# Splitting q and k into high and low parts for the attention scores: GpSimd now writes the low parts where the matmuls read them, with a zero-padded low-k operand

A Trainium2 kernel in raw Bass, reviewed for correctness before it was run.

## The reference

~~~python
import numpy as np
import jax
import jax.numpy as jnp
def _softmax(x, axis=-1):
    return jax.nn.softmax(x, axis=axis)
def _gelu(x):
    return jax.nn.gelu(x, approximate=True)
def _silu(x):
    return jax.nn.silu(x)
def _sigmoid(x):
    return jax.nn.sigmoid(x)
def _layernorm(x, axis=-1, eps=1e-05):
    m = jnp.mean(x, axis=axis, keepdims=True)
    v = jnp.var(x, axis=axis, keepdims=True)
    return (x - m) / jnp.sqrt(v + eps)
def _scatter_add(tgt, idx, src, axis=0):
    return tgt.at[idx].add(src)
def _segment_sum(src, seg, n):
    return jax.ops.segment_sum(src, seg, n)
kernel_name = 'mk_cond_seq_d2_seqx_r8_b1f871'
def setup_inputs(seed: int=0):
    np.random.seed(seed)
    _w = jnp.asarray
    def _rec_inputs():
        import jax
        import jax.numpy as jnp
        _rk = jax.random.key(seed)
        x = 7.22e-05 + 1 * jax.random.normal(jax.random.fold_in(_rk, 1), (2, 512, 128), jnp.float32)
        _lenS = 512 - jax.random.randint(jax.random.fold_in(_rk, 7), (2,), 0, max(1, 512 // 4) + 1, jnp.int32)
        _lenS2 = 512 - jax.random.randint(jax.random.fold_in(_rk, 8), (2,), 0, max(1, 512 // 4) + 1, jnp.int32)
        cond_1024 = 0.0061147 + 1.02565 * jax.random.normal(jax.random.fold_in(_rk, 11), (2, 128), jnp.float32)
        return (x, cond_1024)
    x, cond_1024 = _rec_inputs()
    def _L0_cond_setup():
        import jax, jax.numpy as jnp
        import numpy as np
        DIM = 128
        MLP_RATIO = 4
        EPS = 1e-06
        def rmsnorm(x, w):
            return x * jax.lax.rsqrt(jnp.mean(x * x, axis=-1, keepdims=True) + EPS) * w
        def film(x, cond, w, b):
            ss = cond @ w + b
            scale, shift = jnp.split(ss, 2, axis=-1)
            return x * (1.0 + scale[:, None, :]) + shift[:, None, :]
        key = jax.random.key(seed)
        ks = jax.random.split(key, 16)
        B, N, D = (4, 256, DIM)
        H = D * MLP_RATIO
        s = lambda fan_in: 1.0 / np.sqrt(fan_in)
        return {'x': jax.random.normal(ks[0], (B, N, D), jnp.float32), 'cond': jax.random.normal(ks[1], (B, D), jnp.float32), 'norm1_w': jnp.ones((D,), jnp.float32), 'film1_w': jax.random.normal(ks[2], (D, 2 * D), jnp.float32) * s(D), 'film1_b': jnp.zeros((2 * D,), jnp.float32), 'q_w': jax.random.normal(ks[3], (D, D), jnp.float32) * s(D), 'q_b': jnp.zeros((D,), jnp.float32), 'k_w': jax.random.normal(ks[4], (D, D), jnp.float32) * s(D), 'k_b': jnp.zeros((D,), jnp.float32), 'v_w': jax.random.normal(ks[5], (D, D), jnp.float32) * s(D), 'v_b': jnp.zeros((D,), jnp.float32), 'proj_w': jax.random.normal(ks[6], (D, D), jnp.float32) * s(D), 'proj_b': jnp.zeros((D,), jnp.float32), 'norm2_w': jnp.ones((D,), jnp.float32), 'film2_w': jax.random.normal(ks[7], (D, 2 * D), jnp.float32) * s(D), 'film2_b': jnp.zeros((2 * D,), jnp.float32), 'mlp_w1': jax.random.normal(ks[8], (D, H), jnp.float32) * s(D), 'mlp_b1': jnp.zeros((H,), jnp.float32), 'mlp_w2': jax.random.normal(ks[9], (H, D), jnp.float32) * s(H), 'mlp_b2': jnp.zeros((D,), jnp.float32)}
    _L0_cond_all = _L0_cond_setup()
    _L0_cond_in = {k: v for k, v in _L0_cond_all.items() if k in ('norm1_w', 'film1_w', 'film1_b', 'q_w', 'q_b', 'k_w', 'k_b', 'v_w', 'v_b', 'proj_w', 'proj_b', 'norm2_w', 'film2_w', 'film2_b', 'mlp_w1', 'mlp_b1', 'mlp_w2', 'mlp_b2')}
    del _L0_cond_all
    def _L1_cond_setup():
        import jax, jax.numpy as jnp
        import numpy as np
        B, N, D = (2, 256, 128)
        H, HD = (16, 64)
        E, DD = (8, 512)
        EPS = 1e-05
        def _ln(x, g, b):
            m = jnp.mean(x, axis=-1, keepdims=True)
            v = jnp.var(x, axis=-1, keepdims=True)
            return (x - m) * jax.lax.rsqrt(v + EPS) * g + b
        key = jax.random.key(seed)
        ks = jax.random.split(key, 16)
        s = 0.02
        return {'x': jax.random.normal(ks[0], (B, N, D), jnp.float32), 't': jax.random.normal(ks[1], (B, 1, D), jnp.float32), 'W_ada': jax.random.normal(ks[2], (D, D), jnp.float32) * s, 'b_ada': jnp.zeros((D,), jnp.float32), 'ln1_g': jnp.ones((D,), jnp.float32), 'ln1_b': jnp.zeros((D,), jnp.float32), 'Wqkv': jax.random.normal(ks[3], (3 * H * HD, D), jnp.float32) * s, 'qn_g': jnp.ones((HD,), jnp.float32), 'qn_b': jnp.zeros((HD,), jnp.float32), 'kn_g': jnp.ones((HD,), jnp.float32), 'kn_b': jnp.zeros((HD,), jnp.float32), 'Wout': jax.random.normal(ks[4], (D, H * HD), jnp.float32) * s, 'mlp_g': jnp.ones((D,), jnp.float32), 'mlp_b': jnp.zeros((D,), jnp.float32), 'Wgate': jax.random.normal(ks[5], (E, D), jnp.float32) * s, 'fc1s': jax.random.normal(ks[6], (E, DD, D), jnp.float32) * s, 'b1s': jnp.zeros((E, DD), jnp.float32), 'fc2s': jax.random.normal(ks[7], (E, D, DD), jnp.float32) * s, 'b2s': jnp.zeros((E, D), jnp.float32)}
    _L1_cond_all = _L1_cond_setup()
    _L1_cond_in = {k: v for k, v in _L1_cond_all.items() if k in ('W_ada', 'b_ada', 'ln1_g', 'ln1_b', 'Wqkv', 'qn_g', 'qn_b', 'kn_g', 'kn_b', 'Wout', 'mlp_g', 'mlp_b', 'Wgate', 'fc1s', 'b1s', 'fc2s', 'b2s')}
    del _L1_cond_all
    return {'x': x, 'cond_1024': cond_1024, 'L0_cond_norm1_w': _L0_cond_in['norm1_w'], 'L0_cond_film1_w': _L0_cond_in['film1_w'], 'L0_cond_film1_b': _L0_cond_in['film1_b'], 'L0_cond_q_w': _L0_cond_in['q_w'], 'L0_cond_q_b': _L0_cond_in['q_b'], 'L0_cond_k_w': _L0_cond_in['k_w'], 'L0_cond_k_b': _L0_cond_in['k_b'], 'L0_cond_v_w': _L0_cond_in['v_w'], 'L0_cond_v_b': _L0_cond_in['v_b'], 'L0_cond_proj_w': _L0_cond_in['proj_w'], 'L0_cond_proj_b': _L0_cond_in['proj_b'], 'L0_cond_norm2_w': _L0_cond_in['norm2_w'], 'L0_cond_film2_w': _L0_cond_in['film2_w'], 'L0_cond_film2_b': _L0_cond_in['film2_b'], 'L0_cond_mlp_w1': _L0_cond_in['mlp_w1'], 'L0_cond_mlp_b1': _L0_cond_in['mlp_b1'], 'L0_cond_mlp_w2': _L0_cond_in['mlp_w2'], 'L0_cond_mlp_b2': _L0_cond_in['mlp_b2'], 'L1_cond_W_ada': _L1_cond_in['W_ada'], 'L1_cond_b_ada': _L1_cond_in['b_ada'], 'L1_cond_ln1_g': _L1_cond_in['ln1_g'], 'L1_cond_ln1_b': _L1_cond_in['ln1_b'], 'L1_cond_Wqkv': _L1_cond_in['Wqkv'], 'L1_cond_qn_g': _L1_cond_in['qn_g'], 'L1_cond_qn_b': _L1_cond_in['qn_b'], 'L1_cond_kn_g': _L1_cond_in['kn_g'], 'L1_cond_kn_b': _L1_cond_in['kn_b'], 'L1_cond_Wout': _L1_cond_in['Wout'], 'L1_cond_mlp_g': _L1_cond_in['mlp_g'], 'L1_cond_mlp_b': _L1_cond_in['mlp_b'], 'L1_cond_Wgate': _L1_cond_in['Wgate'], 'L1_cond_fc1s': _L1_cond_in['fc1s'], 'L1_cond_b1s': _L1_cond_in['b1s'], 'L1_cond_fc2s': _L1_cond_in['fc2s'], 'L1_cond_b2s': _L1_cond_in['b2s']}
def reference(x, cond_1024, L0_cond_norm1_w, L0_cond_film1_w, L0_cond_film1_b, L0_cond_q_w, L0_cond_q_b, L0_cond_k_w, L0_cond_k_b, L0_cond_v_w, L0_cond_v_b, L0_cond_proj_w, L0_cond_proj_b, L0_cond_norm2_w, L0_cond_film2_w, L0_cond_film2_b, L0_cond_mlp_w1, L0_cond_mlp_b1, L0_cond_mlp_w2, L0_cond_mlp_b2, L1_cond_W_ada, L1_cond_b_ada, L1_cond_ln1_g, L1_cond_ln1_b, L1_cond_Wqkv, L1_cond_qn_g, L1_cond_qn_b, L1_cond_kn_g, L1_cond_kn_b, L1_cond_Wout, L1_cond_mlp_g, L1_cond_mlp_b, L1_cond_Wgate, L1_cond_fc1s, L1_cond_b1s, L1_cond_fc2s, L1_cond_b2s):
    import jax
    import jax.numpy as jnp
    def _L0_cond_ref(x, cond, norm1_w, film1_w, film1_b, q_w, q_b, k_w, k_b, v_w, v_b, proj_w, proj_b, norm2_w, film2_w, film2_b, mlp_w1, mlp_b1, mlp_w2, mlp_b2):
        import jax, jax.numpy as jnp
        import numpy as np
        DIM = 128
        MLP_RATIO = 4
        EPS = 1e-06
        def rmsnorm(x, w):
            return x * jax.lax.rsqrt(jnp.mean(x * x, axis=-1, keepdims=True) + EPS) * w
        def film(x, cond, w, b):
            ss = cond @ w + b
            scale, shift = jnp.split(ss, 2, axis=-1)
            return x * (1.0 + scale[:, None, :]) + shift[:, None, :]
        B, N, D = x.shape
        x_in = x
        h = film(rmsnorm(x, norm1_w), cond, film1_w, film1_b)
        Q = h @ q_w + q_b
        K = h @ k_w + k_b
        V = h @ v_w + v_b
        scores = jnp.einsum('bnd,bmd->bnm', Q, K) * D ** (-0.5)
        attn = jax.nn.softmax(scores, axis=-1)
        out = jnp.einsum('bnm,bmd->bnd', attn, V)
        x = x_in + (out @ proj_w + proj_b)
        x_in = x
        h = film(rmsnorm(x, norm2_w), cond, film2_w, film2_b)
        h = jax.nn.gelu(h @ mlp_w1 + mlp_b1, approximate=False) @ mlp_w2 + mlp_b2
        return x_in + h
    def _L1_cond_ref(x, t, W_ada, b_ada, ln1_g, ln1_b, Wqkv, qn_g, qn_b, kn_g, kn_b, Wout, mlp_g, mlp_b, Wgate, fc1s, b1s, fc2s, b2s):
        import jax, jax.numpy as jnp
        import numpy as np
        B, N, D = (2, 256, 128)
        H, HD = (16, 64)
        E, DD = (8, 512)
        EPS = 1e-05
        def _ln(x, g, b):
            m = jnp.mean(x, axis=-1, keepdims=True)
            v = jnp.var(x, axis=-1, keepdims=True)
            return (x - m) * jax.lax.rsqrt(v + EPS) * g + b
        b, n, d = x.shape
        shift = jax.nn.silu(t) @ W_ada.T + b_ada
        h = _ln(x, ln1_g, ln1_b) + shift
        qkv = (h @ Wqkv.T).reshape(b, n, 3, H, HD)
        q = _ln(qkv[:, :, 0].transpose(0, 2, 1, 3), qn_g, qn_b)
        k = _ln(qkv[:, :, 1].transpose(0, 2, 1, 3), kn_g, kn_b)
        v = qkv[:, :, 2].transpose(0, 2, 1, 3)
        scores = jnp.einsum('bhnd,bhmd->bhnm', q, k) / jnp.sqrt(jnp.float32(HD))
        attn = jax.nn.softmax(scores, axis=-1)
        o = jnp.einsum('bhnm,bhmd->bhnd', attn, v)
        o = o.transpose(0, 2, 1, 3).reshape(b, n, H * HD)
        x = x + o @ Wout.T
        tok = x.reshape(-1, d)
        bs = tok.shape[0]
        gate = jax.nn.softmax(tok @ Wgate.T, axis=-1)
        k_cap = bs // E
        vals, idx = jax.lax.top_k(gate.T, k_cap)
        idx_flat = idx.T.reshape(-1)
        w = vals.T
        g = _ln(tok[idx_flat], mlp_g, mlp_b).reshape(k_cap, E, d)
        y = jnp.einsum('ked,ehd->keh', g, fc1s) + b1s
        y = jax.nn.gelu(y, approximate=True)
        y = jnp.einsum('keh,edh->ked', y, fc2s) + b2s
        y = y * w[..., None]
        tok = tok.at[idx_flat].add(y.reshape(-1, d))
        return tok.reshape(x.shape)
    x = _L0_cond_ref(x, cond_1024, L0_cond_norm1_w, L0_cond_film1_w, L0_cond_film1_b, L0_cond_q_w, L0_cond_q_b, L0_cond_k_w, L0_cond_k_b, L0_cond_v_w, L0_cond_v_b, L0_cond_proj_w, L0_cond_proj_b, L0_cond_norm2_w, L0_cond_film2_w, L0_cond_film2_b, L0_cond_mlp_w1, L0_cond_mlp_b1, L0_cond_mlp_w2, L0_cond_mlp_b2)
    x = _L1_cond_ref(x, cond_1024[:, None, :], L1_cond_W_ada, L1_cond_b_ada, L1_cond_ln1_g, L1_cond_ln1_b, L1_cond_Wqkv, L1_cond_qn_g, L1_cond_qn_b, L1_cond_kn_g, L1_cond_kn_b, L1_cond_Wout, L1_cond_mlp_g, L1_cond_mlp_b, L1_cond_Wgate, L1_cond_fc1s, L1_cond_b1s, L1_cond_fc2s, L1_cond_b2s)
    return x
_drawn_inputs = setup_inputs
def setup_inputs(seed=0):
    import zlib
    import numpy as np
    out = dict(_drawn_inputs(seed))
    spreads = {'L0_cond_norm1_w': (1.0, 0.2),
     'L0_cond_film1_b': (0.0, 0.1),
     'L0_cond_q_b': (0.0, 0.1),
     'L0_cond_k_b': (0.0, 0.8),
     'L0_cond_v_b': (0.0, 0.1),
     'L0_cond_proj_b': (0.0, 0.1),
     'L0_cond_norm2_w': (1.0, 0.2),
     'L0_cond_film2_b': (0.0, 0.1),
     'L0_cond_mlp_b1': (0.0, 0.1),
     'L0_cond_mlp_b2': (0.0, 0.1),
     'L1_cond_b_ada': (0.0, 0.8),
     'L1_cond_ln1_g': (1.0, 0.6),
     'L1_cond_ln1_b': (0.0, 0.8),
     'L1_cond_qn_g': (1.0, 0.6),
     'L1_cond_qn_b': (0.0, 0.8),
     'L1_cond_kn_g': (1.0, 0.6),
     'L1_cond_kn_b': (0.0, 0.8),
     'L1_cond_mlp_g': (1.0, 0.6),
     'L1_cond_mlp_b': (0.0, 0.8),
     'L1_cond_b1s': (0.0, 0.8),
     'L1_cond_b2s': (0.0, 0.797)}
    factors = {'L1_cond_W_ada': 5.964, 'L1_cond_Wgate': 4.989, 'L1_cond_fc1s': 8.0, 'L1_cond_fc2s': 8.0}
    for name, (base, spread) in spreads.items():
        noise = np.random.default_rng([zlib.crc32(name.encode()), seed]).standard_normal(out[name].shape)
        drawn = base * np.exp(spread * noise) if base else spread * noise
        out[name] = jnp.asarray(drawn.astype(out[name].dtype))
    for name, factor in factors.items():
        out[name] = (out[name] * factor).astype(out[name].dtype)
    return out
~~~

## The kernel before

This version passed the check below.

Parts that the change does not touch are left out, as marked.

~~~python
from contextlib import ExitStack
import concourse.bass as bass
from concourse import mybir
P = 128
F32 = mybir.dt.float32
F32R = mybir.dt.float32r
BF16 = mybir.dt.bfloat16
I32 = mybir.dt.int32
ALU = mybir.AluOpType
ACT = mybir.ActivationFunctionType
AX = mybir.AxisListType.X
BYTES = {F32: 4, F32R: 4, BF16: 2, I32: 4}
ROWS = {}
for _name, _n in (("cond", 2), ("norm1_w", 1), ("film1_b", 2), ("q_b", 1), ("k_b", 1), ("norm2_w", 1),
                  ("film2_b", 2), ("mlp_b1", 4), ("b_ada", 1), ("ln1_g", 1), ("ln1_b", 1), ("kq_g", 1),
                  ("kq_b", 1), ("mlp_g", 1), ("mlp_b", 1), ("b1s", 32)):
    ROWS[_name] = (sum(n for _, n in ROWS.values()), _n)
NROWS = sum(n for _, n in ROWS.values())
EARLY = ROWS["norm2_w"][0]
def wait(eng, semaphore, value):
    if isinstance(value, int) and value <= 0:
        return
# ... lines 23 to 25 left out
def film_attention_then_expert_choice(
# ... lines 27 to 30 left out
    B, N, D = x.shape
    TOK = B * N
    TC = TOK // P
    NC = N // P
    HD = qn_g.shape[0]
    H = Wqkv.shape[0] // 3 // HD
    WC = Wqkv.shape[0] // P
    KC = H * HD // P
    HID = mlp_w1.shape[1]
    HC = HID // P
    E, DD, _ = fc1s.shape
    CAP = TOK // E
    DC = DD // P
    UNITS = H * B
    PER = 4
    STEPS = UNITS // PER
    EPS0, EPS1 = 1e-6, 1e-5
    BITS = 30
    DIGIT = 3
    CANDS = (1 << DIGIT) - 1
    DIGITS = BITS // DIGIT
    NOWHERE = 255.0
    assert D == P and CAP == P and B == 2 and NC == 4 and HD == 64 and HC == DC == 4 and E == 8
    ctx = ExitStack()
    with ctx:
# ... lines 56 to 65 left out
        def sem(name):
            return ctx.enter_context(nc.semaphore(name))
        pair0 = ctx.enter_context(nc.psum_tensor("pair0", [P, 2, 512], F32))
        bank = [pair0[:, 0, :], pair0[:, 1, :]]
        bank += [ctx.enter_context(nc.psum_tensor(f"bank{i}", [P, 512], F32)) for i in range(2, 6)]
        pair = ctx.enter_context(nc.psum_tensor("pair", [P, 2, 512], F32))
# ... lines 72 to 118 left out
        wada = early("wada", [P, D])
        wada_T = early("wada_T", [P, D])
        wgate = early("wgate", [E, D])
        vb0 = early("vb0", [P, D])
        pb0 = early("pb0", [P, D])
        mb0 = early("mb0", [P, D])
        wout = early("wout", [P, H * HD])
        w_all = early("w_all", [P, H, 2 * HD + D])
        wmean = early("wmean", [P, H, 2])
        experts = Area(fc_start)
        fc1_raw = experts("fc1_raw", [P, E, DC, D])
        fc2_raw = experts("fc2_raw", [P, E, DD])
        fc1_T = experts("fc1_T", [P, E, DD])
        fc2_T = experts("fc2_T", [P, E, DC, D])
        b2_all = experts("b2_all", [P, E, D])
        loop = Area(max(early.at, experts.at))
        wqkv_raw = Area(loop.at)("wqkv_raw", [P, WC, D])
        w_start = loop.at
        w_hi = loop("w_hi", [P, H, 2 * HD + D], F32R)
        w_lo = loop("w_lo", [P, H, 2 * HD + D], F32R)
        loop2_start = loop.at
        qk_sq = loop("qk_sq", [P, NC, 2, HD])
        qk_ss = loop("qk_ss", [P, NC, 2])
        qk_ms = loop("qk_ms", [P, NC, 2])
        qk_rstd = loop("qk_rstd", [P, NC, 2])
        qk_n = loop("qk_n", [P, 2, NC, 2, HD])
        v_new = loop("v_new", [P, 2, NC, D])
        v_s = loop("v_s", [P, PER, NC, D])
        kq32 = loop("kq32", [P, 2, N // 2])
        q_s = loop("q_s", [P, 2, 2, N], F32R)
        k_s = loop("k_s", [P, 2, 2, N], F32R)
        lows = loop("lows", [P, 2, 2, N], F32R)
        negmax = loop("negmax", [P, 4])
        probs = loop("probs", [P, 2, N])
        probs_T = loop("probs_T", [P, 2, NC, P])
        row_sum = loop("row_sum", [P, 2, NC])
        o_rec = loop("o_rec", [P, NC])
        moe = Area(loop2_start)
        moe2 = Area(w_start)
        onehot = moe("onehot", [P, TC, E, CAP], F32R)
        onehot_T = moe("onehot_T", [P, E, TOK], F32R)
        tn = moe2("tn", [P, TC, D])
        tn_hi = moe2("tn_hi", [P, TC, D], F32R)
        tn_lo = moe2("tn_lo", [P, TC, D], F32R)
        xa_T = moe2("xa_T", [P, TOK])
        tn_sq = moe2("tn_sq", [P, TC, D])
        y_hi = Area(area_start)("y_hi", [P, E, D], F32R)
        y_lo = Area(area_start + 4 * E * D)("y_lo", [P, E, D], F32R)
        y_sum = Area(area_start + 8 * E * D)("y_sum", [P, 2, D])
        final = Area(area_start + 12 * E * D)("final", [P, TC, D])
        sum_T = Area(area_start + 16 * E * D)("sum_T", [P, TOK])
        xg = moe("xg", [P, E, CAP])
        ug = moe("ug", [P, 2, DC, CAP])
        gate = moe("gate", [P, TC, E])
        gate_x = moe("gate_x", [P, TC, E])
        gate_m = moe("gate_m", [P, 2, TC])
        gate_r = moe("gate_r", [P, TC, E, 2], F32R)
        at_least = moe("at_least", [P, TC, CANDS, E], BF16)
        above = moe("above", [P, TC, E], BF16)
        ties = moe("ties", [P, TC, E], BF16)
        taken = moe("taken", [P, TC, E], BF16)
        rank = moe("rank", [P, TC, E])
        slot_of = moe("slot_of", [P, TC, E])
# ... lines 182 to 212 left out
        qkv_done, sq_done, ss_done, rstd_done, normed, v_taken, v_placed = (
            sem(n) for n in ("qkv_done", "sq_done", "ss_done", "rstd_done", "normed", "v_taken", "v_placed"))
        kqT_done, kq_affine, highs_done, lows_done, q_hi_moved, split_done, o_normed = (
            sem(n) for n in ("kqT_done", "kq_affine", "highs_done", "lows_done", "q_hi_moved", "split_done",
                             "o_normed"))
        o_rec_done = sem("o_rec_done")
# ... lines 219 to 239 left out
        def in_banks(p):
            two = pair0 if isinstance(p, int) and p == 1 else pair
            return two[:, :, :].rearrange("p a (c w) -> p (a c) w", c=2)
        def piece_at(t, p_in, lo=0, hi=P):
            half = p_in % 2 * (N // 2)
            return t[lo:hi, p_in // 2 % 2, :, half:half + N // 2]
        def group_unused(p, p_in):
            return 4 * (p - 2) if p_in % 2 == 0 else 4 * (p - 3)
        def attended(b):
            return UNITS - (B - 1 - b) * PER // B
        POOL_HEADS = H * 3 // 4
        QK_BANKS, WOUT_BANKS, V_BANKS = 2 * KC // 4, KC // 4, H // 4
        W_BANKS = QK_BANKS + WOUT_BANKS + V_BANKS
# ... lines 253 to 264 left out
        for name, halves in (("kq_g", (kn_g, qn_g)), ("kq_b", (kn_b, qn_b))):
            r = late_at(name)
            for half, v in enumerate(halves):
                late_loads.append((late_rows[r:r + 1, half * HD:half * HD + HD], v.rearrange("(a d) -> a d", a=1)))
        block = ctx.enter_context(nc.Block())
        @block.sync
        def _(sp):
            for dst, src in early_loads:
                sp.dma_start(dst, src).then_inc(early_in, 16)
            sp.dma_start(film1[:, :], film1_w).then_inc(film1_in, 16)
            for t, src in ((wq0, q_w), (wk0, k_w), (wv0, v_w)):
# ... lines 276 to 279 left out
            sp.dma_start(wada[:, :], W_ada).then_inc(wada_in, 16)
            for dst, src in late_loads:
                sp.dma_start(dst, src).then_inc(late_in, 16)
            sp.dma_start(film2[:, :], film2_w).then_inc(film2_in, 16)
            sp.dma_start(wp0[:, :], proj_w).then_inc(proj_in, 16)
            sp.dma_start(w10[:, :], mlp_w1).then_inc(mlp_in, 16)
            sp.dma_start(w20[:, :, :], mlp_w2.rearrange("(c p) d -> p c d", p=P)).then_inc(mlp_in, 16)
            sp.dma_start(wout[:, :], Wout).then_inc(wout_in, 16)
            sp.dma_start(wgate[:, :], Wgate).then_inc(wout_in, 16)
            sp.wait_ge(qkv_done, 1)
            sp.wait_ge(h_split, 2)
            sp.wait_ge(w_split, 3)
            sp.dma_start(fc1_raw[:, :, :, :], fc1s.rearrange("e (c p) d -> p e c d", p=P)).then_inc(fc_in, 16)
            sp.dma_start(fc2_raw[:, :, :], fc2s.rearrange("e d h -> d e h")).then_inc(fc_in, 16)
            sp.dma_start(b2_all[:, :, :], b2s.unsqueeze(0).to_broadcast([P, E, D])).then_inc(fc_in, 16)
            for half in range(2):
                sp.wait_ge(final_ready, half + 1)
                sp.dma_start(out[half].rearrange("(c p) d -> p c d", p=P),
                             final[:, half * NC:half * NC + NC, :]).then_inc(stored, 16)
            sp.wait_ge(stored, 32)
        @block.gpsimd
        def _(pool):
            steps = [0]
            def link(ins):
                steps[0] += 1
                ins.then_inc(pool_step, 1)
                pool.wait_ge(pool_step, steps[0])
            link(pool.memset(ident[:, :], 0.0))
            pool.affine_select(out=ident[:, :], in_=ident[:, :], compare_op=ALU.not_equal, fill=1.0, base=0,
                               pattern=[[-1, P]], channel_multiplier=1).then_inc(consts, 1)
            pool.memset(minus_half[:, :], -0.5).then_inc(consts, 1)
            link(pool.memset(ones_bf[:, :], 1.0))
            pool.affine_select(out=before_bf[:, :], in_=ones_bf[:, :], compare_op=ALU.is_gt, fill=0.0, base=0,
                               pattern=[[1, P]], channel_multiplier=-1).then_inc(consts, 1)
            pool.iota(iota_row[:, :], [[1, P]], base=0, channel_multiplier=0,
                      allow_small_or_imprecise_dtypes=True).then_inc(consts, 1)
            pool.wait_ge(consts, 2)
            def norm_scale(k, b, eps):
                pool.wait_ge(norm_ss, 2 * k + b + 1)
                at = slice(b * NC, b * NC + NC)
                link(pool.tensor_scalar(meansq[:, at], sumsq[:, at], 1.0 / D, eps, ALU.mult, ALU.add))
                pool.tensor_tensor(rstd[:, at], meansq[:, at], minus_half[:, at], ALU.pow).then_inc(norm_rstd, 1)
            norm_scale(0, 0, EPS0)
            norm_scale(0, 1, EPS0)
            pool.wait_ge(x_loaded, 16)
            pool.wait_ge(bcast_in, 48)
            pool.wait_ge(norm_done, 2)
            bias = lambda t: t[:, :].unsqueeze(1).to_broadcast([P, TC, D])
            pool.tensor_tensor(x_in[:, :, :], x_in[:, :, :], bias(pb0), ALU.add).then_inc(xpb_ready, 1)
            norm_scale(1, 0, EPS0)
            norm_scale(1, 1, EPS0)
            pool.wait_ge(norm_done, 4)
            pool.tensor_tensor(x_mid[:, :, :], x_mid[:, :, :], bias(mb0), ALU.add).then_inc(xmb_ready, 1)
            pool.wait_ge(w_summed, 1)
            for t in range(2):
                at = slice(t * HD, t * HD + HD)
                last = pool.tensor_tensor(w_all[:, :, at], w_all[:, :, at],
                                          spread(wmean[:, :, t], [P, H, HD]), ALU.add)
            last.then_inc(w_centred, 1)
            pool.wait_ge(w_centred, 2)
            def weights_low(lo, hi):
                pool.tensor_tensor(w_lo[:, lo:hi, :], w_all[:, lo:hi, :], w_hi[:, lo:hi, :].bitcast(F32),
                                   ALU.subtract).then_inc(w_split, 1)
            weights_low(0, POOL_HEADS // 2)
            norm_scale(2, 0, EPS1)
            weights_low(POOL_HEADS // 2, POOL_HEADS)
            norm_scale(2, 1, EPS1)
            def piece_scale(p, lows_before):
                wait(pool, ss_done, p + 1)
                wait(pool, normed, p)
                wait(pool, lows_done, lows_before)
                pool.tensor_tensor(qk_rstd[:, :, :].rearrange("p c t -> p (c t)"),
                                   qk_ms[:, :, :].rearrange("p c t -> p (c t)"),
                                   minus_half[:, 0:2 * NC], ALU.pow).then_inc(rstd_done, 1)
            def piece_low(p, p_in, scales_before):
                wait(pool, highs_done, p + 1)
                wait(pool, rstd_done, scales_before)
                wait(pool, scores_done, group_unused(p, p_in))
                pool.tensor_tensor(piece_at(lows, p_in), kq32[:, :, :], piece_at(k_s, p_in).bitcast(F32),
                                   ALU.subtract).then_inc(lows_done, 1)
            def body(i, last=False):
                for j in range(PER):
                    u = i * PER + j
                    if not (last and j >= PER - 3):
                        piece_scale(u + 3, u + 2)
                    if not (last and j >= PER - 2):
                        piece_low(u + 2, j + 2, UNITS if last else u + 4)
            piece_scale(0, 0)
            piece_scale(1, 0)
            piece_low(0, 0, 2)
            piece_low(1, 1, 2)
            piece_scale(2, 2)
            body(0)
            with pool.Fori(1, STEPS - 1) as i:
                body(i)
            body(STEPS - 1, last=True)
            for b in range(B):
                at = slice(b * NC, b * NC + NC)
                pool.wait_ge(tn_means, NC * (b + 1))
                pool.tensor_tensor(tn[:, at, :], x_att[:, at, :], spread(centre[:, at], [P, NC, D]), ALU.add)\
                    .then_inc(tn_centred, 1)
            pool.wait_ge(tn_ss, TC)
            link(pool.tensor_scalar(meansq[:, :], sumsq[:, :], 1.0 / D, EPS1, ALU.mult, ALU.add))
            link(pool.tensor_tensor(rstd[:, :], meansq[:, :], minus_half[:, :], ALU.pow))
            link(pool.tensor_tensor(tn[:, :, :], tn[:, :, :], spread(rstd[:, :], [P, TC, D]), ALU.mult))
            link(pool.tensor_copy(tn_hi[:, :, :], tn[:, :, :]))
            pool.tensor_tensor(tn_lo[:, :, :], tn[:, :, :], tn_hi[:, :, :].bitcast(F32), ALU.subtract)\
                .then_inc(tn_split, 1)
            pool.wait_ge(slots_ready, 1)
            for c in range(TC // 4 * 3, TC):
                for e in range(E):
# ... lines 391 to 394 left out
        def _(act):
# ... lines 396 to 433 left out
            def copy_weights(n):
                act.wait_ge(wT_done, n + 1)
                src = bank[5 + n % 3]
                if n < QK_BANKS:
                    t, h0 = (1, 0)[n * 4 // KC], n * 8 % H
                    act.activation(w_all[:, h0:h0 + 8, t * HD:t * HD + HD],
                                   src[:, :].rearrange("p (h d) -> p h d", d=HD), ACT.Copy)\
                       .then_inc(wT_copied, 1)
                elif n < QK_BANKS + WOUT_BANKS:
# ... lines 443 to 445 left out
                else:
                    m = n - QK_BANKS - WOUT_BANKS
                    h0 = m // 2 * 8
                    heads = w_all[:, h0:h0 + 8, 2 * HD:2 * HD + D].rearrange("p (k t) d -> p t k d", t=2)
                    act.activation(heads[:, m % 2, :, :],
                                   src[:, :].rearrange("p (h d) -> p h d", d=D), ACT.Copy)\
# ... lines 452 to 459 left out
                               bias=col("mlp_b1", c)).then_inc(gelu0_done, 1)
                if n < V_BANKS:
                    copy_weights(QK_BANKS + WOUT_BANKS + n)
                if n == V_BANKS:
                    act.wait_ge(wT_done, W_BANKS + 1)
                    act.activation(wgate_T[:, :], bank[6][:, 0:E], ACT.Copy).then_inc(wT_copied, 1)
            act.wait_ge(norm_in, 1)
            square(xn, 0)
            act.wait_ge(consts, 2)
            act.activation(table_call[:, 0:1], minus_half[:, 0:1], ACT.Exp)
            into_h(2)
            act.wait_ge(norm_in, 2)
            square(xn, 1)
            def piece_in(p, p_in):
                wait(act, qkv_done, p + 1)
                wait(act, sq_summed, p)
                qkv = in_banks(p)
                act.activation(qk_sq[:, :, :, :].rearrange("p c t d -> p c (t d)"), qkv[:, :, 0:2 * HD],
                               ACT.Square).then_inc(sq_done, 1)
                wait(act, v_placed, p - 1)
                act.activation(v_new[:, p_in % 2, :, :], qkv[:, :, 2 * HD:2 * HD + D], ACT.Copy)\
                   .then_inc(v_taken, 1)
            def piece_place(p, p_in):
                wait(act, v_taken, p + 1)
                wait(act, pv_done, 4 * p - 8)
                heads, chunks = p_in // 2 % 2 * 2, p_in % 2 * 2
                act.activation(v_s[:, heads:heads + 2, chunks:chunks + 2, :],
                               v_new[:, p_in % 2, :, :].rearrange("p (c h) d -> p h c d", h=2), ACT.Copy)\
                   .then_inc(v_placed, 1)
            def piece_affine(p):
                wait(act, kqT_done, p + 1)
                wait(act, lows_done, p)
                act.activation(kq32[:, :, :].rearrange("p h n -> p (h n)"), bank[5][:, :], ACT.Identity,
                               bias=col("kq_b"), scale=col("kq_g")).then_inc(kq_affine, 1)
            def chunk_exp(g, u, c, j):
                wait(act, max_done, g + 1)
                if c == 0:
                    wait(act, o_rec_done, u - 1)
                wait(act, probsT_done, g - 1)
                act.activation(probs[:, c % 2, :], bank[c % 2][:, :], ACT.Exp, bias=negmax[:, c:c + 1],
                               accum_out=row_sum[:, j % 2, c:c + 1]).then_inc(exp_done, 1)
            def copy_probs(g, c):
                wait(act, probsT_done, g + 1)
                wait(act, pv_done, g - 1)
                act.activation(probs_T[:, c % 2, :, :].rearrange("p c n -> p (c n)"), bank[2 + c % 2][:, :],
                               ACT.Copy).then_inc(probs_copied, 1)
            def body(i, first=False, last=False):
                for j in range(PER):
                    u = i * PER + j
                    for c in range(NC):
                        g = u * NC + c
                        if c == 0 and not (last and j >= PER - 3):
                            piece_in(u + 3, j + 3)
                        if c == 1 and not (last and j >= PER - 2):
                            piece_affine(u + 2)
                        if not (first and j == 0 and c < 2):
                            copy_probs(g - 2, c)
                        chunk_exp(g, u, c, j)
                        if c == 3 and not (last and j >= PER - 2):
                            piece_place(u + 2, j + 2)
            piece_in(0, 0)
            piece_in(1, 1)
            piece_affine(0)
# ... lines 523 to 548 left out
            for n in range(2 * E):
                act.wait_ge(fcT_done, n + 1)
                dst = fc1_T[:, n, :] if n < E else fc2_T[:, n - E, :, :].rearrange("p c d -> p (c d)")
                act.activation(dst, bank[1 + n % 4][:, :], ACT.Copy).then_inc(fcT_copied, 1)
            for c in range(TC):
                if c == TC - 1:
# ... lines 555 to 574 left out
        def _(dve):
# ... lines 576 to 610 left out
            def late_cols():
                dve.wait_ge(cols_T, 2)
                link(dve.tensor_copy(cols[:, EARLY:NROWS], bank[0][:, 0:NROWS - EARLY]))
                r = ROWS["kq_g"][0]
                dve.tensor_scalar(cols[HD:P, r:r + 2], cols[HD:P, r:r + 2], float(HD) ** -0.5, None, ALU.mult)
                dve.tensor_copy(wada_T[:, :], bank[0][:, P:2 * P]).then_inc(cols_ready, 1)
            def late_affine():
# ... lines 618 to 670 left out
            link(dve.tensor_reduce(wmean[:, :, :],
                                   w_all[:, :, 0:2 * HD].rearrange("p h (t d) -> p h t d", d=HD), AX, ALU.add, negate=True))
            dve.tensor_scalar(wmean[:, :, :], wmean[:, :, :], 1.0 / HD, None, ALU.mult).then_inc(w_summed, 1)
            dve.wait_ge(w_centred, 1)
            dve.wait_ge(wT_copied, W_BANKS)
# ... lines 676 to 686 left out
            def split_h(b):
                at = slice(b * N, b * N + N)
                dve.wait_ge((h_act, h_dve)[b], 3)
                link(dve.tensor_copy(h_hi[:, at], h_T[:, at]))
                dve.tensor_tensor(h_lo[:, at], h_T[:, at], h_hi[:, at].bitcast(F32), ALU.subtract)\
                   .then_inc(h_split, 1)
            block_out(0)
            sum_squares(2, 0)
            rest = slice(POOL_HEADS, H)
            dve.wait_ge(w_centred, 2)
            dve.tensor_tensor(w_lo[:, rest, :], w_all[:, rest, :], w_hi[:, rest, :].bitcast(F32),
                              ALU.subtract).then_inc(w_split, 1)
            scaled(2, 0, xn)
            block_out(1)
            split_h(0)
            sum_squares(2, 1)
            def piece_ss(p):
                wait(dve, sq_done, p + 1)
                dve.tensor_reduce(qk_ss[:, :, :], qk_sq[:, :, :, :], AX, ALU.add).then_inc(sq_summed, 1)
                wait(dve, sq_summed, p + 1)
                wait(dve, rstd_done, p)
                dve.tensor_scalar(qk_ms[:, :, :], qk_ss[:, :, :], 1.0 / HD, EPS1, ALU.mult, ALU.add)\
                   .then_inc(ss_done, 1)
            def piece_norm(p, p_in):
                wait(dve, rstd_done, p + 1)
                wait(dve, v_taken, p + 1)
                wait(dve, kqT_done, p - 1)
                dve.tensor_tensor(qk_n[:, p_in % 2, :, :, :],
                                  in_banks(p)[:, :, 0:2 * HD].rearrange("p c (t d) -> p c t d", d=HD),
                                  spread(qk_rstd[:, :, :], [P, NC, 2, HD]), ALU.mult).then_inc(normed, 1)
            def piece_high(p, p_in):
                wait(dve, kq_affine, p + 1)
                wait(dve, scores_done, group_unused(p, p_in))
                dve.tensor_copy(piece_at(k_s, p_in), kq32[:, :, :]).then_inc(highs_done, 1)
                wait(dve, highs_done, p + 1)
                dve.tensor_copy(piece_at(q_s, p_in, 0, HD), piece_at(k_s, p_in, HD, P).bitcast(F32))\
                   .then_inc(q_hi_moved, 1)
            def piece_low(p, p_in):
                wait(dve, lows_done, p + 1)
                dve.tensor_copy(piece_at(q_s, p_in, HD, P), piece_at(lows, p_in, HD, P).bitcast(F32))
                wait(dve, q_hi_moved, p + 1)
                dve.tensor_copy(piece_at(k_s, p_in, HD, P), piece_at(k_s, p_in, 0, HD).bitcast(F32))\
                   .then_inc(split_done, 1)
            def chunk_max(g, s):
                wait(dve, scores_done, g + 1)
                dve.tensor_reduce(negmax[:, s:s + 1], bank[s % 2][:, :], AX, ALU.max, negate=True)\
                   .then_inc(max_done, 1)
            def unit_out(u, slot, b):
                o = bank[4][:, :].rearrange("p (c d) -> p c d", d=D)
                wait(dve, pv_done, 4 * u + 4)
                dve.reciprocal(o_rec[:, :], row_sum[:, slot, :]).then_inc(o_rec_done, 1)
                wait(dve, o_rec_done, u + 1)
                wait(dve, o_normed, u)
                for c in range(NC):
                    at = x_att[:, b * NC + c, :]
                    last = dve.scalar_tensor_tensor(out=at, in0=o[:, c, :], scalar=o_rec[:, c:c + 1], in1=at,
                                                    op0=ALU.mult, op1=ALU.add)
                last.then_inc(o_normed, 1)
            def body(i, first=False, last=False):
                for j in range(PER):
                    u = i * PER + j
                    for c in range(NC):
                        g = u * NC + c
                        if c == 3 and not (first and j == 0):
                            unit_out(u - 1, (j + 1) % 2, (j + 3) // 2 % 2)
                        chunk_max(g, c)
                        if c == 0 and not (last and j >= PER - 3):
                            piece_ss(u + 3)
                        if c == 1 and not (last and j >= PER - 2):
                            piece_high(u + 2, j + 2)
                        if c == 2 and not (last and j >= PER - 3):
# ... lines 758 to 788 left out
            link(dve.tensor_reduce(gate_m[:, 0, :], logits, AX, ALU.max))
            dve.tensor_tensor(gate_x[:, :, :], logits, spread(gate_m[:, 0, :], [P, TC, E]), ALU.subtract)\
               .then_inc(logits_sub, 1)
            dve.wait_ge(gate_exp, 1)
# ... lines 793 to 797 left out
            INITS, OPS = 1 + 2 * CANDS, 7
            def settle(n, slot):
                done = INITS + OPS * n
                dve.wait_ge(digit_step, done - 1)
                for half in range(2):
                    at = slice(half * NC, half * NC + NC)
                    dve.tensor_tensor(at_least[:, at, :, :],
                                      gate[:, at, :].unsqueeze(2).to_broadcast([P, NC, CANDS, E]),
                                      cand[:, :, :].bitcast(F32).unsqueeze(1).to_broadcast([P, NC, CANDS, E]),
                                      ALU.is_ge).then_inc(cmp_done, 1)
                dve.tensor_scalar(next_offset[:, :, :], offset[:, slot, :, :], 1.0 / (1 << DIGIT), None,
                                  ALU.mult).then_inc(digit_step, 1)
                dve.tensor_scalar(offset[:, 1 - slot, :, :], offset[:, slot, :, :], 1.0 / (1 << DIGIT), None,
                                  ALU.mult).then_inc(digit_step, 1)
                dve.wait_ge(digit_step, done + 1)
# ... lines 813 to 816 left out
                dve.scalar_tensor_tensor(out=hit[:, :, :], in0=counts, scalar=CAP - 0.5,
                                         in1=offset[:, slot, 0:1, :].to_broadcast([P, CANDS, E]),
                                         op0=ALU.is_ge, op1=ALU.mult).then_inc(digit_step, 1)
                dve.wait_ge(digit_step, done + 4)
# ... lines 821 to 828 left out
            with dve.Fori(0, DIGITS // 2) as m:
                for slot in range(2):
                    settle(2 * m + slot, slot)
            dve.wait_ge(digit_step, INITS + OPS * DIGITS)
            dve.tensor_tensor(above[:, :, :], gate[:, :, :], over(thr[:, :].bitcast(F32)), ALU.is_gt)\
# ... lines 834 to 836 left out
            link(dve.tensor_copy(gate_r[:, :, :, 0], gate[:, :, :]))
            dve.tensor_tensor(gate_r[:, :, :, 1], gate[:, :, :], gate_r[:, :, :, 0].bitcast(F32), ALU.subtract)\
               .then_inc(gate_split, 1)
            dve.wait_ge(ranks_done, 1)
# ... lines 841 to 870 left out
            for e in range(E):
# ... lines 872 to 876 left out
                dve.scalar_tensor_tensor(out=y_lo[:, e, :], in0=y_sum[:, e % 2, :], scalar=w_slot[:, e:e + 1],
                                         in1=y_hi[:, e, :].bitcast(F32), op0=ALU.mult, op1=ALU.subtract)\
                   .then_inc(y_ready, 1)
                if e == 1:
# ... lines 881 to 890 left out
        def _(pe):
            def turn4(dst, srcs):
                for n, s in enumerate(srcs):
                    last = pe.transpose(dst[:, n * P:n * P + P], s, ident[:, :])
                return last
            pe.wait_ge(consts, 1)
# ... lines 897 to 899 left out
            pe.wait_ge(film1_in, 16)
            def film_products(dst, w):
                for part in range(2):
                    last = pe.matmul(dst[:, B * part:B * part + B], w[:, part * D:part * D + D],
                                     cols[:, 0:B], start=True, stop=True)
                return last
# ... lines 906 to 987 left out
            def make_weights(n):
                wait(pe, wT_copied, n - 2)
                dst = bank[5 + n % 3]
                if n < QK_BANKS:
                    last = turn4(dst, [wqkv_raw[:, 4 * n + c, :] for c in range(4)])
                elif n < QK_BANKS + WOUT_BANKS:
                    at = (n - QK_BANKS) * 4
                    last = turn4(dst, [wout[:, (at + c) * P:(at + c + 1) * P] for c in range(4)])
                else:
                    if n == QK_BANKS + WOUT_BANKS:
                        pe.wait_ge(wT_copied, QK_BANKS + WOUT_BANKS)
                    for k in range(4):
                        m = n - QK_BANKS - WOUT_BANKS
                        h = m // 2 * 8 + 2 * k + m % 2
                        part = slice(h % 2 * HD, h % 2 * HD + HD)
                        last = pe.matmul(dst[:, k * D:k * D + D], wqkv_raw[part, 2 * KC + h // 2, :],
                                         wout_T[part, h // 2, :], start=True, stop=True)
                last.then_inc(wT_done, 1)
# ... lines 1006 to 1033 left out
            pe.transpose(bank[6][:, 0:E], wgate[:, :], ident[0:E, 0:E]).then_inc(wT_done, 1)
            down0(0)
            for n in range(HC + 2, 2 * HC):
                up0(n)
            down0(1)
            turn_norm(2, 0)
            pe.wait_ge(h_split, 1)
            pe.wait_ge(w_split, 3)
            pe.wait_ge(wT_copied, W_BANKS + 1)
            def project(p, p_in, head):
                if not (isinstance(p, int) and p == 1):
                    wait(pe, normed, p)
                    wait(pe, v_taken, p)
                for c in range(2):
                    at = (p_in // 2 % 2 * NC + p_in % 2 * 2 + c) * P
                    for n, (h_part, w_part) in enumerate(((h_hi, w_hi), (h_hi, w_lo), (h_lo, w_hi))):
                        last = pe.matmul((pair0 if isinstance(p, int) and p == 1 else pair)[:, c, :], h_part[:, at:at + P],
                                         w_part[:, bass.ds(head, 2), :].rearrange("p h w -> p (h w)"),
                                         start=(n == 0), stop=(n == 2))
                last.then_inc(qkv_done, 1)
            def turn_piece(p, p_in):
                wait(pe, normed, p + 1)
                wait(pe, kq_affine, p)
                turn4(bank[5], [qk_n[:, p_in % 2, 2 * c + h, :, :].rearrange("p t d -> p (t d)")
                                for h in range(2) for c in range(2)]).then_inc(kqT_done, 1)
            def scores(g, u, c, j):
                if c == 0:
                    wait(pe, split_done, u + 2 - j % 2)
                wait(pe, exp_done, g - 1)
                at, slot, h = slice(c * P, c * P + P), j // 2, j % 2
                pe.matmul(bank[c % 2][:, :], q_s[:, slot, h, at], k_s[:, slot, h, :], start=True, stop=False)
                pe.matmul(bank[c % 2][:, :], q_s[0:HD, slot, h, at], lows[0:HD, slot, h, :],
                          start=False, stop=True).then_inc(scores_done, 1)
            def turn_probs(g, c):
                wait(pe, exp_done, g + 1)
                wait(pe, probs_copied, g - 1)
                turn4(bank[2 + c % 2], [probs[:, c % 2, k * P:k * P + P] for k in range(NC)])\
                    .then_inc(probsT_done, 1)
            def mix(g, u, c, slot):
                wait(pe, probs_copied, g + 1)
                if c == 0:
                    wait(pe, v_placed, u + 2 - slot % 2)
                    wait(pe, o_normed, u)
                for k in range(NC):
                    last = pe.matmul(bank[4][:, c * D:c * D + D], probs_T[:, c % 2, k, :],
                                     v_s[:, slot, k, :], start=(k == 0), stop=(k == NC - 1))
                last.then_inc(pv_done, 1)
            def body(i, first=False, last=False):
                for j in range(PER):
                    u = i * PER + j
                    for c in range(NC):
                        g = u * NC + c
                        scores(g, u, c, j)
                        if c == 0 and not (last and j >= PER - 2):
                            turn_piece(u + 2, j + 2)
                        if not (first and j == 0 and c < 2):
                            turn_probs(g - 2, c % 2)
                        if c == 3 and not last:
                            project(u + 4, j, 2 * i + 2)
                        if not (first and j == 0 and c < 3):
                            back = u if c == 3 else u - 1
                            mix(g - 3, back, (c + 1) % NC, j if c == 3 else (j - 1) % PER)
            project(0, 0, 0)
# ... lines 1097 to 1107 left out
            G = UNITS * NC
# ... lines 1109 to 1146 left out
            def before(at, mask, done):
                flat = lambda lo, hi: bank[0][:, at + lo * E:at + hi * E]
                pe.matmul(flat(0, TC), before_bf[:, :], mask[:, :, :].rearrange("p c e -> p (c e)"),
                          start=True, stop=False, skip_group_check=True)
# ... lines 1151 to 1211 left out
            def scatter(e):
                if e == 0:
                    pe.wait_ge(hotT_copied, 2 * TC)
                pe.wait_ge(y_ready, e + 1)
                for b, dst in enumerate((bank[7], bank[5])):
                    for n, part in enumerate((y_hi, y_lo)):
                        last = pe.matmul(dst[:, :], part[:, e, :], onehot_T[:, e, b * N:b * N + N],
                                         start=(e == 0 and n == 0), stop=(e == E - 1 and n == 1))
                    if e == E - 1:
# ... lines 1221 to 1242 left out
_INS = ['x', 'cond_1024'] + ['L0_cond_' + n for n in (
# ... lines 1244 to 1247 left out
def kernel(**inputs):
# ... lines 1249 to 1253 left out
    for name in _INS:
        a = np.ascontiguousarray(inputs[name])
        arrays[f"in_{name}_dram"] = a
        args.append(nc.dram_tensor(f"in_{name}_dram", a.shape, mybir.dt.from_np(a.dtype),
                                   kind="ExternalInput").ap())
    args.append(nc.dram_tensor("out_dram", inputs["x"].shape, F32, kind="ExternalOutput").ap())
# ... lines 1260 to 1263 left out
~~~

## The change

The head loop forms q·k from rounded high and low parts, and this version removes one copy per piece from the Vector engine. GpSimd subtracts twice per piece: the low part of q goes directly into the lower half of `q_s`, and the low part of k goes into the upper half of a new tile, `k_low`. The other half of `k_low` is zeroed once at the start, so the second score matmul can use the same full 128-row stationary operand as the first. `lows_done` now rises by two per piece, and its waits are doubled to match.

~~~diff
--- before.py
+++ after.py
@@ -146,9 +146,9 @@
         v_s = loop("v_s", [P, PER, NC, D])
         kq32 = loop("kq32", [P, 2, N // 2])
         q_s = loop("q_s", [P, 2, 2, N], F32R)
         k_s = loop("k_s", [P, 2, 2, N], F32R)
-        lows = loop("lows", [P, 2, 2, N], F32R)
+        k_low = loop("k_low", [P, 2, 2, N], F32R)
         negmax = loop("negmax", [P, 4])
         probs = loop("probs", [P, 2, N])
         probs_T = loop("probs_T", [P, 2, NC, P])
         row_sum = loop("row_sum", [P, 2, NC])
@@ -312,8 +312,9 @@
             pool.affine_select(out=before_bf[:, :], in_=ones_bf[:, :], compare_op=ALU.is_gt, fill=0.0, base=0,
                                pattern=[[1, P]], channel_multiplier=-1).then_inc(consts, 1)
             pool.iota(iota_row[:, :], [[1, P]], base=0, channel_multiplier=0,
                       allow_small_or_imprecise_dtypes=True).then_inc(consts, 1)
+            link(pool.memset(k_low[HD:P, :, :, :].bitcast(F32), 0.0))
             pool.wait_ge(consts, 2)
             def norm_scale(k, b, eps):
                 pool.wait_ge(norm_ss, 2 * k + b + 1)
                 at = slice(b * NC, b * NC + NC)
@@ -346,18 +347,21 @@
             norm_scale(2, 1, EPS1)
             def piece_scale(p, lows_before):
                 wait(pool, ss_done, p + 1)
                 wait(pool, normed, p)
-                wait(pool, lows_done, lows_before)
+                wait(pool, lows_done, 2 * lows_before)
                 pool.tensor_tensor(qk_rstd[:, :, :].rearrange("p c t -> p (c t)"),
                                    qk_ms[:, :, :].rearrange("p c t -> p (c t)"),
                                    minus_half[:, 0:2 * NC], ALU.pow).then_inc(rstd_done, 1)
             def piece_low(p, p_in, scales_before):
                 wait(pool, highs_done, p + 1)
                 wait(pool, rstd_done, scales_before)
                 wait(pool, scores_done, group_unused(p, p_in))
-                pool.tensor_tensor(piece_at(lows, p_in), kq32[:, :, :], piece_at(k_s, p_in).bitcast(F32),
-                                   ALU.subtract).then_inc(lows_done, 1)
+                for lo, dst in ((HD, q_s), (0, k_low)):
+                    hi = lo + HD
+                    pool.tensor_tensor(piece_at(dst, p_in, lo, hi), kq32[lo:hi, :, :],
+                                       piece_at(k_s, p_in, lo, hi).bitcast(F32), ALU.subtract)\
+                        .then_inc(lows_done, 1)
             def body(i, last=False):
                 for j in range(PER):
                     u = i * PER + j
                     if not (last and j >= PER - 3):
@@ -487,9 +491,9 @@
                                v_new[:, p_in % 2, :, :].rearrange("p (c h) d -> p h c d", h=2), ACT.Copy)\
                    .then_inc(v_placed, 1)
             def piece_affine(p):
                 wait(act, kqT_done, p + 1)
-                wait(act, lows_done, p)
+                wait(act, lows_done, 2 * p)
                 act.activation(kq32[:, :, :].rearrange("p h n -> p (h n)"), bank[5][:, :], ACT.Identity,
                                bias=col("kq_b"), scale=col("kq_g")).then_inc(kq_affine, 1)
             def chunk_exp(g, u, c, j):
                 wait(act, max_done, g + 1)
@@ -721,10 +725,9 @@
                 wait(dve, highs_done, p + 1)
                 dve.tensor_copy(piece_at(q_s, p_in, 0, HD), piece_at(k_s, p_in, HD, P).bitcast(F32))\
                    .then_inc(q_hi_moved, 1)
             def piece_low(p, p_in):
-                wait(dve, lows_done, p + 1)
-                dve.tensor_copy(piece_at(q_s, p_in, HD, P), piece_at(lows, p_in, HD, P).bitcast(F32))
+                wait(dve, lows_done, 2 * p + 2)
                 wait(dve, q_hi_moved, p + 1)
                 dve.tensor_copy(piece_at(k_s, p_in, HD, P), piece_at(k_s, p_in, 0, HD).bitcast(F32))\
                    .then_inc(split_done, 1)
             def chunk_max(g, s):
@@ -1061,9 +1064,9 @@
                     wait(pe, split_done, u + 2 - j % 2)
                 wait(pe, exp_done, g - 1)
                 at, slot, h = slice(c * P, c * P + P), j // 2, j % 2
                 pe.matmul(bank[c % 2][:, :], q_s[:, slot, h, at], k_s[:, slot, h, :], start=True, stop=False)
-                pe.matmul(bank[c % 2][:, :], q_s[0:HD, slot, h, at], lows[0:HD, slot, h, :],
+                pe.matmul(bank[c % 2][:, :], q_s[:, slot, h, at], k_low[:, slot, h, :],
                           start=False, stop=True).then_inc(scores_done, 1)
             def turn_probs(g, c):
                 wait(pe, exp_done, g + 1)
                 wait(pe, probs_copied, g - 1)
~~~

## The check

The check is the build for the chip, then a run in the instruction-level simulator with its race detector on. The run must end, and the outputs must be finite and agree with the reference within bounds. The ways it can end:

A. it passes
B. a data race: two accesses to the same memory (SBUF, PSUM or DRAM) that nothing orders, a PSUM bank conflict among them
C. a semaphore race: a wait that different increments can meet, or an increment or clear that is not ordered with a wait and can change what the wait sees
D. deadlock or hang: instructions wait on each other for ever, whether the build finds the cycle, the simulator stops, or the run times out
E. NaN or inf turns up in an output or on the way
F. wrong values: finite, but they differ from the reference by more than the check allows
G. a read of memory that was never written or still holds another tile's data, or an access out of bounds
H. the build refuses the kernel: no space, an operand or instruction that the hardware rules do not allow, or a check of the builder such as low-precision accumulation
I. the chip stops the program with an error

## The review, before the run

**Least trusted: the zero fill and its dtype.** `k_low` is F32R, and `link(pool.memset(k_low[HD:P, :, :, :].bitcast(F32), 0.0))` writes half of it as F32. Every other visible write to an F32R tile that a matmul reads is issued with F32R output; `.bitcast(F32)` otherwise appears on inputs. If the build requires every producer of an F32R matmul operand to write F32R, this line would be refused. Nothing shown states such a rule, and zero has the same bits either way. This remains the main doubt.

**Zero fill, memory and order.** `k_low` takes the place and size of `lows` (8192 bytes per partition), so later offsets do not move. It lies beyond `loop2_start`. `wqkv_raw` needs 24·128·4 = 12288 bytes and fits inside `w_hi` (16384), so it cannot touch `k_low`. The `moe` tiles that overlay this area belong to the phase after the loop.

GpSimd waits for the fill through `link`. The chain to PE is then `lows_done`, the DVE wait, `split_done`, and `wait(pe, split_done, u + 2 - j % 2)`. The fill covers both slots, both heads and all N columns, so the K=128 read finds no unwritten byte.

**Layout and values.** The `kq_g` halves are `(kn_g, qn_g)`, so rows 0–63 of `kq32` are k and rows 64–127 are q. GpSimd writes `q_s[HD:P] = q - q_hi` and `k_low[0:HD] = k - k_hi`, on matching partitions. The first matmul gives q_hi·k_hi + q_lo·k_hi. The second gives q_hi·k_lo + q_lo·0. These are the same three terms as before, and q_lo is finite.

**`k_s[HD:P]`.** It holds q_hi until DVE overwrites it with k_hi. GpSimd's first subtraction and the DVE copy into `q_s[0:HD]` both read it. The overwrite waits for `lows_done >= 2 * p + 2` and `q_hi_moved >= p + 1`, so both reads are finished.

**`q_s` now has two writers.** DVE writes partitions 0–63 and GpSimd writes 64–127, so they are disjoint. Against PE's earlier reads, GpSimd has its own `wait(pool, scores_done, group_unused(p, p_in))`. For p=4 the slot was last used by units 0 and 1, which is 8 groups, and the formula gives 4·2 = 8. For p=5 it gives 4·2 = 8 again. The increment is on the second matmul, after both reads of `q_s`. The new write reaches PE through `split_done`.

**`lows_done` counts.**
- Each piece gives 2 increments, 64 over 32 pieces, all from GpSimd.
- Prologue: `piece_scale(2, 2)` waits for 4 after two `piece_low` calls, which supply 4.
- Body: `piece_scale(u+3, u+2)` waits for 2(u+2), and pieces 0 to u+1 have supplied exactly that.
- ACT waits for 2p before rewriting `kq32`. Piece p cannot contribute early, because its subtraction needs `highs_done`, which needs that ACT write.
- DVE waits for 2p+2. Piece p+1 needs a later DVE `highs_done`, so no other increments can satisfy the wait.
- Every threshold falls on a piece boundary. Multiplying a loop expression is already done in `group_unused`.

**Deadlock.** The order of pieces and the edges between engines are unchanged; only the scale of one semaphore changed. The added `link` shifts `pool_step` through its Python counter, and no link sits inside `Fori`.

**Checked and safe.**
- `consts` still receives 4 increments, and the extra link adds none.
- Operands start at partitions 0 or 64.
- The score group keeps `start=True`, then `stop=True`, in the same bank of 512 columns.
- GpSimd touches only SBUF.
- DVE loses a copy that carried no increment.

**Residual.** An omitted line that still named `lows` or waited on the old `lows_done` scale would break, but all visible users were converted.

Chances: A 0.66, B 0.04, C 0.02, D 0.02, E 0.01, F 0.02, G 0.01, H 0.21, I 0.01.

Forecast: A.

## The result

The version failed with a data race.

~~~text
RaceCondition: Serialization hazard (Pool instruction with Q7 core 4 writing SBUF partitions 64-79 then Pool instruction with Q7 core 0 writing SBUF partitions 64-79): the earlier instruction is Pool instruction #11 and engine Pool is only synchronized with Pool instructions through #9 when the current instruction issues; two Q7 cores both reading, or both writing, the same 16 SBUF partitions at the same time can corrupt data and hang the Pool engine (seen on trn2 hardware). Make the Pool engine wait for the earlier instruction's completion before it issues the current one.
Earlier instruction:
I-214 :  PL Iota out=[dt.float32@iota_row_52_set:[[128, 128], [1, 128]]] pattern=[[1, 128]] base=0 channel_multiplier=0  update:S[consts]++1
Current instruction:
I-215 :  PL Memset out=[dt.float32@k_low_117_set+131072:[[2048, 64], [1, 2048]]] mode=Const constant=0  update:S[pool_step]++1
~~~

## The repair

A later version passed the same check. Against the failing version:

~~~diff
--- before.py
+++ after.py
@@ -307,18 +307,19 @@
             link(pool.memset(ident[:, :], 0.0))
             pool.affine_select(out=ident[:, :], in_=ident[:, :], compare_op=ALU.not_equal, fill=1.0, base=0,
                                pattern=[[-1, P]], channel_multiplier=1).then_inc(consts, 1)
             pool.memset(minus_half[:, :], -0.5).then_inc(consts, 1)
             link(pool.memset(ones_bf[:, :], 1.0))
             pool.affine_select(out=before_bf[:, :], in_=ones_bf[:, :], compare_op=ALU.is_gt, fill=0.0, base=0,
                                pattern=[[1, P]], channel_multiplier=-1).then_inc(consts, 1)
             pool.iota(iota_row[:, :], [[1, P]], base=0, channel_multiplier=0,
                       allow_small_or_imprecise_dtypes=True).then_inc(consts, 1)
+            pool.wait_ge(consts, 4)
             link(pool.memset(k_low[HD:P, :, :, :].bitcast(F32), 0.0))
             pool.wait_ge(consts, 2)
             def norm_scale(k, b, eps):
                 pool.wait_ge(norm_ss, 2 * k + b + 1)
                 at = slice(b * NC, b * NC + NC)
                 link(pool.tensor_scalar(meansq[:, at], sumsq[:, at], 1.0 / D, eps, ALU.mult, ALU.add))
                 pool.tensor_tensor(rstd[:, at], meansq[:, at], minus_half[:, at], ALU.pow).then_inc(norm_rstd, 1)
             norm_scale(0, 0, EPS0)
             norm_scale(0, 1, EPS0)
~~~

## Why

**The fault.** The added zero fill was issued while an earlier GpSimd instruction could still be running on the same partitions through other Q7 cores.

~~~python
pool.iota(iota_row[:, :], [[1, P]], base=0, channel_multiplier=0,
          allow_small_or_imprecise_dtypes=True).then_inc(consts, 1)
link(pool.memset(k_low[HD:P, :, :, :].bitcast(F32), 0.0))
~~~

The two instructions share no bytes. One writes `iota_row`, the other `k_low`. What they share is partitions.

**The arithmetic.** The iota's output is `[[128, 128], [1, 128]]`, all 128 partitions. The message gives its core 4 partitions 64-79. The fill's output is `k_low_117_set+131072:[[2048, 64], [1, 2048]]`. Since 131072 = 64 · 2048, it starts at partition 64 and covers 64 partitions.

For this instruction the message gives partitions 64-79 to core 0. The core is therefore counted from the instruction's own first partition. By the same count, cores 0 to 3 of the fill would meet cores 4 to 7 of the iota; the message names only the first pair.

**The missing order.** `link` puts its wait after the instruction it wraps, so the fill's own `link` orders what follows it, not what precedes it. The last wait before the fill is the one in `link(pool.memset(ones_bf[:, :], 1.0))`. After it come the `before_bf` affine_select and the iota, with only increments of `consts` and no wait.

That fits the message: Pool is synchronized "through #9", and the iota is #11. If waits are not numbered, that makes the `ones_bf` memset #9 and the affine_select #10. Core 0 can finish its share of the iota, begin the fill and write partitions 64-79 while core 4 is still writing there.

The existing `pool.wait_ge(consts, 2)` stands after the fill. Moving it in front would not be enough by the counts (not run). Four instructions each add 1 to `consts`, and the first two can satisfy a wait for 2 with the iota still open.

**Why the version before was free of this.** In the lines shown, its GpSimd instructions start at partition 0. Core k then has the same 16 partitions in each, and back-to-back instructions do not put two cores on one group.

**The repair.** It is one line, `pool.wait_ge(consts, 4)`, before the fill. The visible increments of `consts` are the `ident` affine_select, the `minus_half` memset, the `before_bf` affine_select and the iota. All four must have completed before the fill is issued. This is a real cure, since it supplies the completion wait the message asks for. It also covers the affine_select. The later wait for 2 on the same engine becomes redundant.

**What has nothing to do with it.** The doubled `lows_done` thresholds, the removed copy, the K=128 matmul and the F32 view of the fill all stand unchanged in the version that passed.

The new subtractions in `piece_low` that start at partition 64 needed no repair either. `wait(pool, rstd_done, scales_before)` finishes the full-width `piece_scale` before them. `wait(pool, lows_done, 2 * lows_before)` finishes them before the next `piece_scale`. Their two halves use disjoint partitions.

**Not settled.** The checker reports missing order; no run shows the overlap corrupting data here. Other cures, such as issuing the fill as GpSimd's first instruction or zeroing all 128 partitions of `k_low`, are not run.

## On a chip

Yes, it could do harm: the tool message says that two Q7 cores both writing the same 16 partitions at once can corrupt data and hang the Pool engine, and that this was seen on trn2 hardware. The Trainium skill's GPSIMD Engine Reference supports the overlap, since a core goes on to the next Pool instruction when its own share is done. How often the two writes would meet in this kernel is not shown.

## The review in hindsight

The review closed the fill's ordering with "GpSimd waits for the fill through `link`". That is right, but it orders only what comes after the fill. What was still in flight when the fill was issued was never asked. The code answers it: the iota just above has `.then_inc(consts, 1)` and no wait, and the affine_select before it is the same.

The second gap lies behind "Operands start at partitions 0 or 64", a true line listed as safe. Nothing more was asked about the start partition. For GpSimd it also decides which core serves which partitions. The fill is the first GpSimd instruction in the shown order that does not start at partition 0, and it follows full-width ones.

The search for races looked only for shared bytes. One fact was hard to have beforehand: the GPSIMD Engine Reference gives core k fixed partitions, which would put 64-79 on core 4 both times. The count from the start partition comes from the tool message. The code alone showed an unordered, overlapping partition range. By that page's mapping one core would write both, so the code could raise a doubt but not settle it.

The largest doubt, the F32 write into an F32R tile, is closed by the repaired version, which keeps that line and passes. The checks of `lows_done`, layout and values stand.

## What to carry to other kernels

When a change adds a GpSimd instruction that starts at a partition other than 0, or narrows one to such a range, list every GpSimd instruction still open at that point. If one of them covers the same partitions from another start and both instructions read there, or both write there, wait for its completion first, even when the two share no byte. A wait placed after the new instruction does not order it against the earlier ones; make the same check for the GpSimd instructions that follow it, which do need a wait or an explicit drain if they cover its partitions from another start and both read there, or both write there. A wait on a shared counter must ask for a value that the counter cannot reach while one of the instructions to be covered is still open: here 4, not 2.
